# A change to a kernel

A Trainium2 kernel in raw Bass. Each change is traced through the code before it is run; then its result is given, and at the end why.

## The inputs

From the reference program:

~~~python
kernel_name = 'mk_xattn_ffn_d1_seqx_r8_5ab14e'
~~~

The reference program's inputs, by name, type and shape:

~~~text
x: float32 [4, 256, 256]
itok_BxS_13_99985: int32 [4, 256]
ctx_2048: float32 [4, 256, 256]
L0_ffn_gate_W_packed: int32 [2048, 128]
L0_ffn_gate_scales: float32 [2048, 8]
L0_ffn_up_W_packed: int32 [2048, 128]
L0_ffn_up_scales: float32 [2048, 8]
L0_ffn_down_W_packed: int32 [256, 1024]
L0_ffn_down_scales: float32 [256, 64]
~~~

## The kernel

This version passes the check below.

~~~python
import concourse.bass as bass
from concourse import mybir
from contextlib import ExitStack
P = 128
TOKENS, D = 1024, 256
TT = TOKENS // P
KT = D // P
CHUNK = 512
CT = CHUNK // P
E = 4
EF = E * 256
QI = E * KT
EI = 2 * QI
PER_EXPERT = 12500 // E
EPS = 1e-5
WARM_UP = 10
N = 2048
NT = N // P
NPAIR = NT // 2
BLOCK = 32
FP4_SHIFT = 64.0
EARLY = 2
LATE = NPAIR - EARLY
H_AT = {6: 2, 7: 3, 15: 4, 16: 5}
W_AT = {8: 0, 9: 1, 12: 2, 13: 3}
STATS_AT = {2: (1, 0), 3: (1, 1), 10: (2, 0), 11: (2, 1)}
NORM_AT = {4: (1, 0), 5: (1, 1), 12: (2, 0), 13: (2, 1)}
MASK_AT = {4: 4, 5: 5, 6: 6, 7: 7}
DECODE_AT = {6: 0, 9: 1}
def xattn_ffn(nc, x, tok, ctx_w, gate_w, gate_s, up_w, up_s, down_w, down_s, out):
    fp32, f32r, bf16 = mybir.dt.float32, mybir.dt.float32r, mybir.dt.bfloat16
    i32, u16, fp8 = mybir.dt.int32, mybir.dt.uint16, mybir.dt.float8e4
    ALU, ACT = mybir.AluOpType, mybir.ActivationFunctionType
    ds = bass.ds
    stack = ExitStack()
    with stack:
        def sb(name, shape, dt):
            return stack.enter_context(nc.sbuf_tensor(name, shape, dt))
        def sem(name):
            return stack.enter_context(nc.semaphore(name))
        x_sb = sb("x_sb", [P, TT, D], fp32)
        ident = sb("ident", [P, P], fp32)
        neg_half = sb("neg_half", [P, TT], fp32)
        warm = sb("warm", [1, 2], fp32)
        stats = sb("stats", [P, TT, 6], fp32)
        mean_var = sb("mean_var", [P, TT, 2], fp32)
        var = sb("var", [P, TT], fp32)
        rstd = sb("rstd", [P, TT], fp32)
        ctx_sb = sb("ctx_sb", [P, TT * D], fp32)
        def all_masks(words):
            return words.bitcast(bf16).rearrange("p (j e t) -> p j e t", j=CT, e=E)
        d_pk = sb("d_pk", [P, KT * N // 2], i32)
        words = CT * E * P // 2
        small = d_pk[0:TT, words:]
        below = small[:, 0:2 * P].bitcast(fp32).rearrange("j (k t) -> j k t", k=2)
        mask_row = small[:, 2 * P:4 * P].bitcast(bf16).rearrange("j (e t) -> j e t", e=E)
        pick = small[:, 4 * P:8 * P].bitcast(bf16).rearrange("k (j t) -> k j t", j=TT)
        mask = (all_masks(d_pk[:, 0:words]), all_masks(ctx_sb[:, 0:words]))
        outT_sb = ctx_sb[:, 0:KT * CHUNK].rearrange("p (h t) -> p h t", h=KT)
        h_sb = sb("h_sb", [P, CT, D], fp32)
        cT_hi = sb("cT_hi", [P, KT, EF], f32r)
        cT_lo = sb("cT_lo", [P, KT, EF], f32r)
        hT_hi = sb("hT_hi", [P, KT, TOKENS], f32r)
        hT_lo = sb("hT_lo", [P, KT, TOKENS], f32r)
        act_sb = sb("act_sb", [P, 2, CHUNK], fp32)
        zeros = act_sb[:, 0, 0:CHUNK // 2].bitcast(bf16)
        prod_sb = [sb("prod0", [P, CHUNK], fp32), sb("prod1", [P, CHUNK], fp32), None]
        prod_hi = sb("prod_hi", [P, 3, CHUNK], f32r)
        prod_lo = sb("prod_lo", [P, 3, CHUNK], f32r)
        gu_pk = sb("gu_pk", [P, 2, NT * 128], i32)
        gu_sc = sb("gu_sc", [P, 2, NPAIR, 16], fp32)
        d_sc = sb("d_sc", [P, KT * N // BLOCK], fp32)
        d_scx = sb("d_scx", [P, KT, 128], fp32)
        code_hi = sb("code_hi", [P, 512], u16)
        code_lh = sb("code_lh", [P, 512], u16)
        code_mag = sb("code_mag", [P, 512], u16)
        code_sgn = sb("code_sgn", [P, 512], u16)
        gu_code = sb("gu_code", [P, 512], u16)
        d_code = sb("d_code", [P, 256], u16)
        gu_nat = sb("gu_nat", [P, 2, 2, D], fp32)
        tok_sb = gu_nat[0:TT, 0, 0, 0:P].bitcast(i32)
        d_nat = sb("d_nat", [P, KT, 2, P], fp32)
        prod_sb[2] = d_nat[:, :, :, :].rearrange("p h i n -> p (h i n)")
        wgu_hi = sb("wgu_hi", [P, 2, KT, N], f32r)
        wgu_lo = sb("wgu_lo", [P, 2, KT, N], f32r)
        wd_hi = sb("wd_hi", [P, NT * D], f32r)
        wd_lo = sb("wd_lo", [P, NT * D], f32r)
        bank = [stack.enter_context(nc.psum_tensor(f"bank{b}", [P, 512], fp32)) for b in range(8)]
        ps_z = bank[0:2]
        ps_y = (bank[4:6], bank[2:4])
        ps_gate, ps_up, ps_o = (bank[0], bank[2]), (bank[1], bank[3]), bank[4:6]
        ps_h, ps_w = bank[6], bank[7]
        ps_mask = bank[4:6] + bank[2:4] + bank[2:4] * 2
        ps_out = (bank[6], bank[7])
        s_tok = sem("s_tok")
        s_x, s_ctx = [sem("s_x0"), sem("s_x1"), sem("s_x2")], [sem("s_ctx0"), sem("s_ctx1")]
        s_gusc, s_dsc = sem("s_gusc"), sem("s_dsc")
        s_gupk, s_dpk = [sem("s_gupk0"), sem("s_gupk1")], sem("s_dpk")
        s_out = [sem(f"s_out{n}") for n in range(4)]
        warm_ok = sem("warm_ok")
        pick_ok, ident_ok, pow_ok = sem("pick_ok"), sem("ident_ok"), sem("pow_ok")
        scales_ok = sem("scales_ok")
        mask_step, mask_rows = sem("mask_step"), sem("mask_rows")
        mask_ps, mask_ok = sem("mask_ps"), sem("mask_ok")
        ln_step = sem("ln_step")
        var_ready = sem("var_ready")
        rstd_ready = sem("rstd_ready")
        cT_ps, cT_hi_ok, cT_lo_ok = sem("cT_ps"), sem("cT_hi_ok"), sem("cT_lo_ok")
        h_ready = sem("h_ready")
        h_ps, h_hi_ok, h_lo_ok = sem("h_ps"), sem("h_hi_ok"), sem("h_lo_ok")
        z_ready = sem("z_ready")
        silu_ready = sem("silu_ready")
        a_ready = sem("a_ready")
        am_ready = sem("am_ready")
        a_hi_ok, a_lo_ok = sem("a_hi_ok"), sem("a_lo_ok")
        y_done = sem("y_done")
        x1_ready = sem("x1_ready")
        gu_step, d_step = sem("gu_step"), sem("d_step")
        gu_codes, d_codes = sem("gu_codes"), sem("d_codes")
        gu_nat_ok, d_nat_ok = sem("gu_nat_ok"), sem("d_nat_ok")
        w_ps, w_hi_ok, w_lo_ok = sem("w_ps"), sem("w_hi_ok"), sem("w_lo_ok")
        gate_ready, up_ready = sem("gate_ready"), sem("up_ready")
        gelu_ready = sem("gelu_ready")
        inter_ready = sem("inter_ready")
        i_hi_ok, i_lo_ok = sem("i_hi_ok"), sem("i_lo_ok")
        o_ready = sem("o_ready")
        outT_ok = sem("outT_ok")
        out_ps = sem("out_ps")
        res_ready = sem("res_ready")
        def piece_gu_late(t, m):
            return 2 * EARLY + 3 * t + 1 + m
        def piece_d_early(t):
            return 2 * EARLY + 3 * t
        def piece_d_late(t):
            return 2 * EARLY + 2 * LATE + t
        def piece_d(t):
            return piece_d_early(t) if t < LATE else piece_d_late(t)
        def h_bank(piece):
            return ps_w if piece in (1, 3) else ps_h
        def gu_bank(m, piece):
            return ps_h if m == 1 and piece >= 2 * EARLY else ps_w
        def finished(batch, half):
            t0 = CT * (batch % 2)
            return slice(2 * half, 2 * half + 2) if batch == 0 else slice(t0, t0 + CT)
        x_v = x.rearrange("(j p) d -> p j d", p=P)
        out_v = out.rearrange("(j p) d -> p j d", p=P)
        chunk_cols = [slice(c * CHUNK, (c + 1) * CHUNK) for c in range(2)]
        block = stack.enter_context(nc.Block())
        @block.sync
        def _(sp):
            ctx_v = ctx_w.rearrange("(b p) c -> p b c", p=P)
            ctx_blocks = ctx_sb[:, :].rearrange("p (b c) -> p b c", b=TT)
            for half in range(2):
                tiles = slice(2 * half, 2 * half + 2)
                sp.dma_start(x_sb[:, tiles, :], x_v[:, tiles, :]).then_inc(s_x[half], 16)
            sp.dma_start(tok_sb[:, :], tok.rearrange("(j p) -> j p", p=P)).then_inc(s_tok, 16)
            for half in range(2):
                blocks = slice(CT * half, CT * half + CT)
                sp.dma_start(ctx_blocks[:, blocks, :], ctx_v[:, blocks, :]).then_inc(s_ctx[half], 16)
            sp.dma_start(x_sb[:, CT:TT, :], x_v[:, CT:TT, :]).then_inc(s_x[2], 16)
            for m, s in enumerate((gate_s, up_s)):
                sp.dma_start(gu_sc[:, m, :, :],
                             s.rearrange("(p g i) b -> p g (i b)", g=NPAIR, i=2)).then_inc(s_gusc, 16)
            sp.dma_start(d_sc[:, :].rearrange("p (h b) -> p h b", h=KT),
                         down_s.rearrange("(h p) b -> p h b", p=P)).then_inc(s_dsc, 16)
            for part in range(2):
                cols = slice(part * N // 2, (part + 1) * N // 2)
                for m, w in enumerate((gate_w, up_w)):
                    sp.dma_start(gu_pk[:, m, cols],
                                 w.rearrange("(p i) c -> p (i c)", i=NT)[:, cols]).then_inc(s_gupk[part], 16)
            sp.wait_ge(mask_ok, TT)
            sp.wait_ge(am_ready, QI)
            sp.dma_start(d_pk[:, :].rearrange("p (h c) -> p h c", h=KT),
                         down_w.rearrange("(h p) c -> p h c", p=P)).then_inc(s_dpk, 16)
            for n in range(4):
                sp.wait_ge(res_ready, n + 1)
                sp.dma_start(out_v[:, 2 * n:2 * n + 2, :], x_sb[:, 2 * n:2 * n + 2, :]).then_inc(s_out[n], 16)
            for n in range(4):
                sp.wait_ge(s_out[n], 16)
        @block.gpsimd
        def _(pool):
            nc.gpsimd.memset(zeros[:, :], 0.0).then_inc(warm_ok, 1)
            nc.gpsimd.memset(pick[:, :, :], 0.0).then_inc(pick_ok, 1)
            nc.gpsimd.memset(ident[:, :], 0.0).then_inc(ident_ok, 1)
            nc.gpsimd.memset(neg_half[:, :], -0.5).then_inc(pow_ok, 1)
            pool.wait_ge(pick_ok, 1)
            nc.gpsimd.affine_select(out=pick[:, :, :], in_=pick[:, :, :], compare_op=ALU.not_equal, fill=1.0,
                                    base=0, pattern=[[-1, TT], [0, P]], channel_multiplier=1).then_inc(pick_ok, 1)
            pool.wait_ge(ident_ok, 1)
            nc.gpsimd.affine_select(out=ident[:, :], in_=ident[:, :], compare_op=ALU.not_equal, fill=1.0,
                                    base=0, pattern=[[-1, P]], channel_multiplier=1).then_inc(ident_ok, 1)
            pool.wait_ge(pow_ok, 1)
            def inv_std(batch, half=1):
                pool.wait_ge(var_ready, half + 1 if batch == 0 else batch + 2)
                t = finished(batch, half)
                nc.gpsimd.tensor_tensor(rstd[:, t], var[:, t], neg_half[:, t], ALU.pow).then_inc(rstd_ready, 1)
            def masked(n):
                c, e = n // QI, n % QI // KT
                pool.wait_ge(a_ready, n + 1)
                if n % QI == 0:
                    pool.wait_ge(mask_ok, CT * (c + 1))
                item = prod_sb[n % 3][:, :].rearrange("p (j t) -> p j t", j=CT)
                nc.gpsimd.tensor_tensor(item, item, mask[c][:, :, e, :],
                                        ALU.mult).then_inc(am_ready, 1)
            def dequant_gu(g):
                pool.wait_ge(gu_codes, g + 1)
                for m in range(2):
                    nc.gpsimd.tensor_tensor(
                        gu_nat[:, m, :, :].rearrange("p i (b c) -> p (i b) c", c=BLOCK),
                        gu_code[:, 256 * m:256 * (m + 1)].bitcast(fp8).rearrange("p (b c) -> p b c", c=BLOCK),
                        gu_sc[:, m, g, :].unsqueeze(2).to_broadcast([P, 16, BLOCK]),
                        ALU.mult).then_inc(gu_nat_ok, 1)
            def dequant_d(g):
                pool.wait_ge(d_codes, g + 1)
                nc.gpsimd.tensor_tensor(
                    d_nat[:, :, :, :].rearrange("p h i q -> p h q i"),
                    d_code[:, :].bitcast(fp8).rearrange("p (h q i) -> p h q i", h=KT, i=2),
                    d_scx[:, :, :].unsqueeze(3).to_broadcast([P, KT, P, 2]),
                    ALU.mult).then_inc(d_nat_ok, 1)
            def lo_inter(n, u):
                pool.wait_ge(i_hi_ok, n + 1)
                nc.gpsimd.tensor_tensor(prod_lo[:, 1 - u, :], prod_sb[1 - u][:, :], prod_hi[:, 1 - u, :].bitcast(fp32),
                                        ALU.subtract).then_inc(i_lo_ok, 1)
            inv_std(0, 0)
            inv_std(0, 1)
            masked(0)
            masked(1)
            masked(2)
            pool.wait_ge(s_gusc, 32)
            nc.gpsimd.tensor_scalar(gu_sc[:, :, :, :].rearrange("p m g b -> p (m g b)"),
                                    gu_sc[:, :, :, :].rearrange("p m g b -> p (m g b)"),
                                    FP4_SHIFT, 1.0, ALU.mult, ALU.mult).then_inc(scales_ok, 1)
            pool.wait_ge(s_dsc, 16)
            nc.gpsimd.tensor_scalar(d_scx[:, :, :].rearrange("p h (b s) -> p (h b) s", s=2),
                                    d_sc[:, :].unsqueeze(2).to_broadcast([P, KT * N // BLOCK, 2]),
                                    FP4_SHIFT, 1.0, ALU.mult, ALU.mult).then_inc(scales_ok, 1)
            pool.wait_ge(scales_ok, 2)
            for n in range(3, EI):
                masked(n)
                if n in DECODE_AT:
                    dequant_gu(DECODE_AT[n])
                if n in (3, 11):
                    inv_std(n // QI + 1)
            dequant_d(0)
            for t in range(NPAIR):
                if t < LATE:
                    dequant_gu(t + EARLY)
                lo_inter(2 * t, 0)
                if t + 1 < NPAIR:
                    dequant_d(t + 1)
                lo_inter(2 * t + 1, 1)
                if t == 1:
                    inv_std(3)
            with pool.Fori(NPAIR, 2 * NPAIR) as t:
                for u in range(2):
                    lo_inter(2 * t + u, u)
        def products(psum, terms, first=True, last=True):
            n = 0
            for w_hi, w_lo, m_hi, m_lo in terms:
                for w, m in ((w_hi, m_hi), (w_hi, m_lo), (w_lo, m_hi)):
                    mm = nc.tensor.matmul(psum, w, m, start=first and n == 0,
                                          stop=last and n == 3 * len(terms) - 1, skip_group_check=True)
                    n += 1
            return mm
        @block.tensor
        def _(pe):
            def spread_mask(j):
                if j >= CT:
                    pe.wait_ge(mask_ok, j - 1)
                nc.tensor.matmul(ps_mask[j][:, :], pick[:, j, :], mask_row[:, :, :],
                                 start=True, stop=True).then_inc(mask_ps, 1)
            def transpose_h(piece, psum, taken=None):
                pe.wait_ge(h_ready, CT * (piece // 2 + 1))
                if taken is not None:
                    pe.wait_ge(h_lo_ok, taken)
                for j in range(CT):
                    mm = nc.tensor.transpose(psum[:, j * P:(j + 1) * P],
                                             h_sb[:, j, piece % 2 * P:(piece % 2 + 1) * P], ident[:, :])
                mm.then_inc(h_ps, 1)
            def transpose_gu(g, m, piece):
                psum = gu_bank(m, piece)
                if piece:
                    pe.wait_ge(w_lo_ok, piece - 1 if psum is ps_h else piece)
                pe.wait_ge(gu_nat_ok, 2 * g + m + 1)
                for kt in range(KT):
                    for i in range(2):
                        c = (2 * kt + i) * P
                        mm = nc.tensor.transpose(psum[:, c:c + P], gu_nat[:, m, i, kt * P:(kt + 1) * P],
                                                 ident[:, :])
                mm.then_inc(w_ps, 1)
            def transpose_d(g, piece):
                pe.wait_ge(w_lo_ok, piece - 1 if g and g <= LATE else piece)
                pe.wait_ge(d_nat_ok, g + 1)
                for i in range(2):
                    for hb in range(KT):
                        c = (2 * i + hb) * P
                        mm = nc.tensor.transpose(ps_w[:, c:c + P], d_nat[:, hb, i, :], ident[:, :])
                mm.then_inc(w_ps, 1)
            def expert_in(n):
                c, q = n // QI, n % QI
                if n >= 2:
                    pe.wait_ge(a_ready, n - 1)
                for kt in range(KT):
                    if n == QI:
                        pe.wait_ge(h_lo_ok, KT + kt + 1)
                    mm = products(ps_z[n % 2][:, :],
                                  [(cT_hi[:, kt, q * P:(q + 1) * P], cT_lo[:, kt, q * P:(q + 1) * P],
                                    hT_hi[:, kt, chunk_cols[c]], hT_lo[:, kt, chunk_cols[c]])],
                                  first=kt == 0, last=kt == KT - 1)
                mm.then_inc(z_ready, 1)
            def first_expert_in():
                def part(w, m, kt, start=False, stop=False):
                    return nc.tensor.matmul(ps_z[0][:, :], w[:, kt, 0:P], m[:, kt, chunk_cols[0]],
                                            start=start, stop=stop)
                for kt in range(KT):
                    pe.wait_ge(cT_lo_ok, kt + 1)
                    pe.wait_ge(h_hi_ok, kt + 1)
                    part(cT_hi, hT_hi, kt, start=kt == 0)
                    part(cT_lo, hT_hi, kt)
                for kt in range(KT):
                    pe.wait_ge(h_lo_ok, kt + 1)
                    mm = part(cT_hi, hT_lo, kt, stop=kt == KT - 1)
                mm.then_inc(z_ready, 1)
            def expert_out(n):
                c, e, f = n // QI, n % QI // KT, n % KT
                pe.wait_ge(a_lo_ok, n + 1)
                for j in range(CT):
                    cols = slice(j * P, (j + 1) * P)
                    mm = products(ps_y[c][j // 2][:, j % 2 * D:(j % 2 + 1) * D],
                                  [(prod_hi[:, n % 3, cols], prod_lo[:, n % 3, cols],
                                    cT_hi[:, f, e * D:(e + 1) * D], cT_lo[:, f, e * D:(e + 1) * D])],
                                  first=n % QI == 0 and j % 2 == 0, last=n % QI == QI - 1)
                mm.then_inc(y_done, 1)
            def gate_up(n):
                c, i = n // NT, n % NT
                for m, (psum, ready) in enumerate(((ps_gate, gate_ready), (ps_up, up_ready))):
                    products(psum[n % 2][:, :],
                             [(wgu_hi[:, m, kt, i * P:(i + 1) * P], wgu_lo[:, m, kt, i * P:(i + 1) * P],
                               hT_hi[:, kt, chunk_cols[c]], hT_lo[:, kt, chunk_cols[c]]) for kt in range(KT)]
                             ).then_inc(ready, 1)
            def down(n):
                i, u = n % NT, 1 - n % 2
                w = [slice(i * D + hb * P, i * D + (hb + 1) * P) for hb in range(KT)]
                pe.wait_ge(i_hi_ok, n + 1)
                for hb in range(KT):
                    nc.tensor.matmul(ps_o[hb][:, :], wd_hi[:, w[hb]], prod_hi[:, u, :], start=i == 0, stop=False)
                    nc.tensor.matmul(ps_o[hb][:, :], wd_lo[:, w[hb]], prod_hi[:, u, :], start=False, stop=False)
                pe.wait_ge(i_lo_ok, n + 1)
                for hb in range(KT):
                    mm = nc.tensor.matmul(ps_o[hb][:, :], wd_hi[:, w[hb]], prod_lo[:, u, :], start=False,
                                          stop=i == NT - 1)
                    if i == NT - 1:
                        mm.then_inc(o_ready, 1)
            def transpose_out(c):
                pe.wait_ge(outT_ok, KT * (c + 1))
                for pair in range(2):
                    for j in range(2):
                        for hb in range(KT):
                            t = (2 * pair + j) * P
                            mm = nc.tensor.transpose(ps_out[pair][:, (2 * j + hb) * P:(2 * j + hb + 1) * P],
                                                     outT_sb[:, hb, t:t + P], ident[:, :])
                    mm.then_inc(out_ps, 1)
            pe.wait_ge(warm_ok, 1)
            for n in range(WARM_UP):
                nc.tensor.matmul(bank[6][:, :], zeros[:, 0:P], zeros[:, :], start=True, stop=True)
            pe.wait_ge(ident_ok, 2)
            def transpose_c(half):
                pe.wait_ge(s_ctx[half], 16)
                for kt in range(KT):
                    for b in range(4):
                        r = (4 * half + b) * D + kt * P
                        mm = nc.tensor.transpose(bank[2 * half + kt][:, b * P:(b + 1) * P],
                                                 ctx_sb[:, r:r + P], ident[:, :])
                    mm.then_inc(cT_ps, 1)
            transpose_c(0)
            for j in range(CT):
                pe.wait_ge(h_ready, j + 1)
                for kt, psum in enumerate((ps_h, ps_w)):
                    mm = nc.tensor.transpose(psum[:, j * P:(j + 1) * P],
                                             h_sb[:, j, kt * P:(kt + 1) * P], ident[:, :])
                    if j == CT - 1:
                        mm.then_inc(h_ps, 1)
            first_expert_in()
            pe.wait_ge(pick_ok, 2)
            pe.wait_ge(mask_rows, 1)
            for j in range(CT):
                spread_mask(j)
            expert_in(1)
            for n in range(2, EI):
                if n == QI // 2:
                    pe.wait_ge(cT_lo_ok, 4)
                expert_in(n)
                if n == 2:
                    pe.wait_ge(mask_ok, CT)
                    transpose_c(1)
                if n in H_AT:
                    transpose_h(H_AT[n], h_bank(H_AT[n]), taken=H_AT[n] if H_AT[n] > 3 else 2)
                if n >= 3:
                    expert_out(n - 3)
                if n in MASK_AT:
                    if n == min(MASK_AT):
                        pe.wait_ge(cT_lo_ok, 4)
                    spread_mask(MASK_AT[n])
                if n in W_AT:
                    transpose_gu(W_AT[n] // 2, W_AT[n] % 2, W_AT[n])
            expert_out(EI - 3)
            expert_out(EI - 2)
            transpose_h(H_AT[EI], ps_h, taken=H_AT[EI])
            expert_out(EI - 1)
            pe.wait_ge(h_lo_ok, 6)
            pe.wait_ge(w_lo_ok, 2)
            pe.wait_ge(a_ready, EI)
            for t in range(NPAIR):
                if t > 0:
                    pe.wait_ge(w_lo_ok, 2 * (t + 1) if t < EARLY else piece_gu_late(t - EARLY, 1) + 1)
                gate_up(2 * t)
                transpose_d(t, piece_d(t))
                if t > 0:
                    down(2 * t - 1)
                if t == 0:
                    pe.wait_ge(x1_ready, 4)
                if t == NPAIR - 1:
                    transpose_h(6, ps_h)
                    pe.wait_ge(w_lo_ok, piece_d(t) + 1)
                    transpose_h(7, ps_w)
                gate_up(2 * t + 1)
                if t < LATE:
                    transpose_gu(t + EARLY, 0, piece_gu_late(t, 0))
                else:
                    pe.wait_ge(w_lo_ok, piece_d(t) + 1)
                down(2 * t)
                if t < LATE:
                    transpose_gu(t + EARLY, 1, piece_gu_late(t, 1))
            pe.wait_ge(h_lo_ok, 8)
            for n in range(NT, 2 * NT):
                gate_up(n)
                if n == NT + 1:
                    transpose_out(0)
                down(n - 1)
            down(2 * NT - 1)
            transpose_out(1)
        @block.scalar
        def _(act):
            def hi_part(dst, src):
                return nc.scalar.activation(dst, src, ACT.Copy)
            def take_mask(j):
                act.wait_ge(mask_ps, j + 1)
                nc.scalar.copy(mask[j // CT][:, j % CT, :, :].rearrange("p e t -> p (e t)"),
                               ps_mask[j][:, :]).then_inc(mask_ok, 1)
            def hi_h(piece, psum):
                act.wait_ge(h_ps, piece + 1)
                hi_part(hT_hi[:, piece % 2, chunk_cols[piece // 2 % 2]], psum[:, :]).then_inc(h_hi_ok, 1)
            def silu(n):
                act.wait_ge(z_ready, n + 1)
                nc.scalar.activation(act_sb[:, n % 2, :], ps_z[n % 2][:, :], ACT.Silu).then_inc(silu_ready, 1)
            def hi_a(n):
                act.wait_ge(am_ready, n + 1)
                if n >= 3:
                    act.wait_ge(y_done, n - 2)
                hi_part(prod_hi[:, n % 3, :], prod_sb[n % 3][:, :]).then_inc(a_hi_ok, 1)
            def hi_gu(g, m, piece, psum=ps_w):
                act.wait_ge(w_ps, piece + 1)
                hi_part(wgu_hi[:, m, :, ds(g * D, D)],
                        psum[:, :].rearrange("p (k n) -> p k n", k=KT)).then_inc(w_hi_ok, 1)
            def hi_d(g, piece):
                act.wait_ge(w_ps, piece + 1)
                hi_part(wd_hi[:, ds(g * 2 * D, 2 * D)], ps_w[:, :]).then_inc(w_hi_ok, 1)
            def gelu(n, u):
                act.wait_ge(gate_ready, n + 1)
                nc.scalar.activation(act_sb[:, u, :], ps_gate[u][:, :],
                                     ACT.Gelu_apprx_tanh).then_inc(gelu_ready, 1)
            def hi_inter(n, u):
                act.wait_ge(inter_ready, n + 1)
                hi_part(prod_hi[:, 1 - u, :], prod_sb[1 - u][:, :]).then_inc(i_hi_ok, 1)
            def take_out(c):
                act.wait_ge(o_ready, KT * c + 1)
                nc.scalar.copy(outT_sb[:, 0, :], ps_o[0][:, :]).then_inc(outT_ok, 1)
            act.wait_ge(pow_ok, 1)
            nc.scalar.activation(warm[:, 0:1], neg_half[0:1, 0:1], ACT.Silu)
            def hi_c(half, kt):
                act.wait_ge(cT_ps, 2 * half + kt + 1)
                hi_part(cT_hi[:, kt, half * 512:half * 512 + 512], bank[2 * half + kt][:, :]).then_inc(cT_hi_ok, 1)
            hi_c(0, 0)
            hi_c(0, 1)
            hi_h(0, ps_h)
            hi_h(1, ps_w)
            silu(0)
            for j in range(CT):
                take_mask(j)
            silu(1)
            hi_a(0)
            for n in range(2, EI):
                silu(n)
                if n in H_AT:
                    hi_h(H_AT[n], h_bank(H_AT[n]))
                if n == 2:
                    hi_c(1, 0)
                hi_a(n - 1)
                if n == 2:
                    hi_c(1, 1)
                if n in MASK_AT:
                    take_mask(MASK_AT[n])
                if n in W_AT:
                    hi_gu(W_AT[n] // 2, W_AT[n] % 2, W_AT[n])
            hi_a(EI - 1)
            hi_h(H_AT[EI], ps_h)
            nc.scalar.activation(warm[:, 1:2], neg_half[0:1, 0:1], ACT.Gelu_apprx_tanh)
            def chunk0_pair(t, early, last=False):
                gelu(2 * t, 0)
                hi_d(t, piece_d_early(t) if early else piece_d_late(t))
                hi_inter(2 * t, 0)
                if last:
                    hi_h(6, ps_h)
                    hi_h(7, ps_w)
                gelu(2 * t + 1, 1)
                if early:
                    hi_gu(t + EARLY, 0, piece_gu_late(t, 0))
                hi_inter(2 * t + 1, 1)
                if early:
                    hi_gu(t + EARLY, 1, piece_gu_late(t, 1), ps_h)
            with act.Fori(0, LATE) as t:
                chunk0_pair(t, True)
            with act.Fori(LATE, NPAIR - 1) as t:
                chunk0_pair(t, False)
            chunk0_pair(NPAIR - 1, False, last=True)
            gelu(NT, 0)
            hi_inter(NT, 0)
            take_out(0)
            gelu(NT + 1, 1)
            hi_inter(NT + 1, 1)
            with act.Fori(NPAIR + 1, 2 * NPAIR) as t:
                for u in range(2):
                    gelu(2 * t + u, u)
                    hi_inter(2 * t + u, u)
            take_out(1)
        @block.vector
        def _(dve):
            tt, ts, stt = nc.vector.tensor_tensor, nc.vector.tensor_scalar, nc.vector.scalar_tensor_tensor
            def lo_part(dst, src, hi):
                return tt(dst, src, hi.bitcast(fp32), ALU.subtract)
            def ln_stats(batch, half):
                t0, base = CT * (batch % 2), 8 * batch
                for j in range(t0 + 2 * half, t0 + 2 * half + 2):
                    nc.vector.bn_stats(stats[:, j, :], x_sb[:, j, :]).then_inc(ln_step, 1)
                dve.wait_ge(ln_step, base + 4 * half + 2)
                for j in range(t0 + 2 * half, t0 + 2 * half + 2):
                    nc.vector.bn_aggr(mean_var[:, j, :], stats[:, j, :]).then_inc(ln_step, 1)
                if batch == 0 or half == 1:
                    dve.wait_ge(ln_step, base + 4 * half + 4)
                    tiles = finished(batch, half)
                    ts(var[:, tiles], mean_var[:, tiles, 1], EPS, None, ALU.add).then_inc(var_ready, 1)
            def normalise(batch, half):
                dve.wait_ge(rstd_ready, half + 1 if batch == 0 else batch + 2)
                for k in (2 * half, 2 * half + 1):
                    j = CT * (batch % 2) + k
                    ts(h_sb[:, k, :], x_sb[:, j, :], mean_var[:, j, 0:1], rstd[:, j:j + 1],
                       ALU.subtract, ALU.mult).then_inc(h_ready, 1)
            def lo_h(piece, psum):
                dve.wait_ge(h_hi_ok, piece + 1)
                kt, cols = piece % 2, chunk_cols[piece // 2 % 2]
                lo_part(hT_lo[:, kt, cols], psum[:, :], hT_hi[:, kt, cols]).then_inc(h_lo_ok, 1)
            def gated(n):
                if n >= 3:
                    dve.wait_ge(a_lo_ok, n - 2)
                dve.wait_ge(silu_ready, n + 1)
                tt(prod_sb[n % 3][:, :], act_sb[:, n % 2, :], ps_z[n % 2][:, :], ALU.mult).then_inc(a_ready, 1)
            def lo_a(n):
                dve.wait_ge(a_hi_ok, n + 1)
                lo_part(prod_lo[:, n % 3, :], prod_sb[n % 3][:, :], prod_hi[:, n % 3, :]).then_inc(a_lo_ok, 1)
            def residual1(c, pair):
                dve.wait_ge(y_done, QI * (c + 1))
                tiles = slice(CT * c + 2 * pair, CT * c + 2 * pair + 2)
                tt(x_sb[:, tiles, :], x_sb[:, tiles, :],
                   ps_y[c][pair][:, :].rearrange("p (j d) -> p j d", j=2), ALU.add).then_inc(x1_ready, 1)
            def decode(pk, n, shape, out_code, step, done, g):
                def v(tensor):
                    return tensor[:, 0:n].rearrange(shape[0], **shape[1])
                nib_hi, nib = v(code_hi), v(code_lh)
                shl, land, lor = ALU.logical_shift_left, ALU.bitwise_and, ALU.bitwise_or
                ts(nib_hi, pk, 4, 0x0f00, shl, land).then_inc(step, 1)
                dve.wait_ge(step, 4 * g + 1)
                stt(nib, pk, 0x000f, nib_hi, land, lor).then_inc(step, 1)
                dve.wait_ge(step, 4 * g + 2)
                ts(code_mag[:, 0:n], code_lh[:, 0:n], 2, 0x1c1c, shl, land).then_inc(step, 1)
                ts(code_sgn[:, 0:n], code_lh[:, 0:n], 4, 0x8080, shl, land).then_inc(step, 1)
                dve.wait_ge(step, 4 * g + 4)
                tt(out_code, code_mag[:, 0:n], code_sgn[:, 0:n], lor).then_inc(done, 1)
            gu_half = gu_pk[:, :, :].bitcast(u16).rearrange("p m (g c two) -> p m g c two", g=NPAIR, two=2)
            d_half = d_pk[:, :].bitcast(u16).rearrange("p (h q g two) -> p h g q two", h=KT, g=NPAIR, two=2)
            def decode_gu(g):
                decode(gu_half[:, :, ds(g, 1), :, 0], 512, ("p (m o c) -> p m o c", dict(m=2, o=1)),
                       gu_code[:, :], gu_step, gu_codes, g)
            def decode_d(g):
                decode(d_half[:, :, ds(g, 1), :, 0], 256, ("p (h o q) -> p h o q", dict(h=KT, o=1)),
                       d_code[:, :], d_step, d_codes, g)
            def lo_gu(g, m, piece, psum=ps_w):
                dve.wait_ge(w_hi_ok, piece + 1)
                cols = ds(g * D, D)
                lo_part(wgu_lo[:, m, :, cols], psum[:, :].rearrange("p (k n) -> p k n", k=KT),
                        wgu_hi[:, m, :, cols]).then_inc(w_lo_ok, 1)
            def lo_d(g, piece):
                dve.wait_ge(w_hi_ok, piece + 1)
                cols = ds(g * 2 * D, 2 * D)
                lo_part(wd_lo[:, cols], ps_w[:, :], wd_hi[:, cols]).then_inc(w_lo_ok, 1)
            for half in range(2):
                dve.wait_ge(s_x[half], 16)
                ln_stats(0, half)
            dve.wait_ge(s_tok, 16)
            for k in range(2):
                ts(below[:, k, :], tok_sb[:, :], float((k + 2) * PER_EXPERT), None,
                   ALU.is_lt).then_inc(mask_step, 1)
            ts(mask_row[:, 0, :], tok_sb[:, :], float(PER_EXPERT), None, ALU.is_lt)
            ts(mask_row[:, 3, :], tok_sb[:, :], float(3 * PER_EXPERT), None, ALU.is_ge)
            normalise(0, 0)
            normalise(0, 1)
            def lo_c(half, kt):
                dve.wait_ge(cT_hi_ok, 2 * half + kt + 1)
                cols = slice(half * 512, half * 512 + 512)
                lo_part(cT_lo[:, kt, cols], bank[2 * half + kt][:, :], cT_hi[:, kt, cols]).then_inc(cT_lo_ok, 1)
            for kt in range(KT):
                lo_c(0, kt)
            for kt, psum in enumerate((ps_h, ps_w)):
                lo_h(kt, psum)
            dve.wait_ge(mask_step, 2)
            for k in range(2):
                op = stt(mask_row[:, k + 1, :], tok_sb[:, :], float((k + 1) * PER_EXPERT), below[:, k, :],
                         ALU.is_ge, ALU.mult)
            op.then_inc(mask_rows, 1)
            gated(0)
            dve.wait_ge(s_x[2], 16)
            dve.wait_ge(s_gupk[0], 32)
            for n in range(1, EI):
                gated(n)
                if n in H_AT:
                    lo_h(H_AT[n], h_bank(H_AT[n]))
                if n == 2:
                    lo_c(1, 0)
                lo_a(n - 1)
                if n == 2:
                    lo_c(1, 1)
                if n in W_AT:
                    lo_gu(W_AT[n] // 2, W_AT[n] % 2, W_AT[n])
                if n in DECODE_AT:
                    decode_gu(DECODE_AT[n])
                if n in (9, 10):
                    residual1(0, n - 9)
                if n == 10:
                    dve.wait_ge(x1_ready, 2)
                if n in STATS_AT:
                    ln_stats(*STATS_AT[n])
                if n in NORM_AT:
                    normalise(*NORM_AT[n])
            dve.wait_ge(s_dpk, 16)
            decode_d(0)
            lo_a(EI - 1)
            lo_h(H_AT[EI], ps_h)
            dve.wait_ge(s_gupk[1], 32)
            def multiply(n, u):
                dve.wait_ge(gelu_ready, n + 1)
                dve.wait_ge(up_ready, n + 1)
                tt(prod_sb[1 - u][:, :], act_sb[:, u, :], ps_up[u][:, :], ALU.mult).then_inc(inter_ready, 1)
            def chunk0_pair(t, early, first=False, last=False):
                if first:
                    residual1(1, 0)
                    residual1(1, 1)
                if early:
                    decode_gu(t + EARLY)
                multiply(2 * t, 0)
                lo_d(t, piece_d_early(t) if early else piece_d_late(t))
                if not last:
                    decode_d(t + 1)
                else:
                    lo_h(6, ps_h)
                    lo_h(7, ps_w)
                multiply(2 * t + 1, 1)
                if early:
                    lo_gu(t + EARLY, 0, piece_gu_late(t, 0))
                    lo_gu(t + EARLY, 1, piece_gu_late(t, 1), ps_h)
            chunk0_pair(0, True, first=True)
            dve.wait_ge(x1_ready, 4)
            ln_stats(3, 0)
            chunk0_pair(1, True)
            ln_stats(3, 1)
            chunk0_pair(2, True)
            normalise(3, 0)
            normalise(3, 1)
            with dve.Fori(3, LATE) as t:
                chunk0_pair(t, True)
            with dve.Fori(LATE, NPAIR - 1) as t:
                chunk0_pair(t, False)
            chunk0_pair(NPAIR - 1, False, last=True)
            def take_out(c):
                dve.wait_ge(o_ready, KT * c + 2)
                nc.vector.tensor_copy(outT_sb[:, 1, :], ps_o[1][:, :]).then_inc(outT_ok, 1)
            def residual2(c):
                for pair in range(2):
                    n = 2 * c + pair
                    tiles = slice(2 * n, 2 * n + 2)
                    dve.wait_ge(out_ps, n + 1)
                    tt(x_sb[:, tiles, :], x_sb[:, tiles, :],
                       ps_out[pair][:, :].rearrange("p (j h) -> p j h", j=2), ALU.add).then_inc(res_ready, 1)
            multiply(NT, 0)
            take_out(0)
            multiply(NT + 1, 1)
            residual2(0)
            with dve.Fori(NPAIR + 1, 2 * NPAIR) as t:
                for u in range(2):
                    multiply(2 * t + u, u)
            take_out(1)
            residual2(1)
_IN = [("x", (TOKENS, D), "float32"), ("itok_BxS_13_99985", (TOKENS,), "int32"), ("ctx_2048", (EF, D), "float32"),
       ("L0_ffn_gate_W_packed", (N, D // 2), "int32"), ("L0_ffn_gate_scales", (N, D // BLOCK), "float32"),
       ("L0_ffn_up_W_packed", (N, D // 2), "int32"), ("L0_ffn_up_scales", (N, D // BLOCK), "float32"),
       ("L0_ffn_down_W_packed", (D, N // 2), "int32"), ("L0_ffn_down_scales", (D, N // BLOCK), "float32")]
def kernel(**inputs):
    import numpy as np
    import concourse.bacc as bacc
    from concourse.bass_utils import run_bass_kernel_spmd
    nc = bacc.Bacc("TRN2", target_bir_lowering=False, num_devices=1)
    arrays, args = {}, []
    for name, shape, dtype in _IN:
        a = np.ascontiguousarray(inputs[name]).reshape(shape)
        arrays[f"in_{name}"] = a
        args.append(nc.dram_tensor(f"in_{name}", a.shape, mybir.dt.from_np(a.dtype), kind="ExternalInput").ap())
    args.append(nc.dram_tensor("out_x", (TOKENS, D), mybir.dt.float32, kind="ExternalOutput").ap())
    xattn_ffn(nc, *args)
    result = run_bass_kernel_spmd(nc, [arrays], core_ids=[0])
    return result.results[0]["out_x"].reshape(4, 256, 256)
~~~

## The check

Each version is built for the chip and then run in the instruction-level simulator with its race detector on. The run must end, and the outputs must be finite and agree with the reference within bounds. A version can fail by a data race, a semaphore race, a deadlock, NaN or inf, wrong values, a read of memory that it has not written, or a refusal by the build. The simulator fills memory that was never written with NaN and refuses most reads of bytes that still belong to an earlier tile. The race detector takes semaphore waits and drains, with what follows from them, as order. Queue order serves between TensorE's matmuls and transposes, except in the row-tile case below; on another engine it does not order a compute instruction's write after an earlier compute instruction's read, whatever the distance. It also counts as data races, when nothing orders them, two engines on one PSUM bank and 32-partition quadrant, reads included; two matmuls from different row tiles of one tiling mode into one bank and quadrant; and two Pool instructions in which different Q7 cores both read or both write the same 16 partitions, the cores being counted from each operand's start partition. A wait on an engine's compute instruction covers its earlier compute instructions. Most reads of SBUF or PSUM bytes last written under another tensor's name are refused, padding included.

## Change 1, to the kernel above

~~~diff
--- before.py
+++ after.py
@@ -123,6 +123,7 @@
         gelu_ready = sem("gelu_ready")
         inter_ready = sem("inter_ready")
         i_hi_ok, i_lo_ok = sem("i_hi_ok"), sem("i_lo_ok")
+        last_lo_ok = sem("last_lo_ok")
         o_ready = sem("o_ready")
         outT_ok = sem("outT_ok")
         out_ps = sem("out_ps")
@@ -251,9 +252,10 @@
                 lo_inter(2 * t + 1, 1)
                 if t == 1:
                     inv_std(3)
-            with pool.Fori(NPAIR, 2 * NPAIR) as t:
+            with pool.Fori(NPAIR, 2 * NPAIR - 1) as t:
                 for u in range(2):
                     lo_inter(2 * t + u, u)
+            lo_inter(2 * NT - 2, 0)
         def products(psum, terms, first=True, last=True):
             n = 0
             for w_hi, w_lo, m_hi, m_lo in terms:
@@ -351,9 +353,23 @@
                                           stop=i == NT - 1)
                     if i == NT - 1:
                         mm.then_inc(o_ready, 1)
+            def last_down():
+                halves = [slice(h * CHUNK // 2, (h + 1) * CHUNK // 2) for h in range(2)]
+                w = [slice((NT - 1) * D + hb * P, (NT - 1) * D + (hb + 1) * P) for hb in range(KT)]
+                for h, cols in enumerate(halves):
+                    pe.wait_ge(i_hi_ok, 2 * NT + h)
+                    for hb in range(KT):
+                        for wd in (wd_hi, wd_lo):
+                            nc.tensor.matmul(ps_o[hb][:, cols], wd[:, w[hb]], prod_hi[:, 0, cols],
+                                             start=False, stop=False, skip_group_check=True)
+                for h, cols in enumerate(halves):
+                    pe.wait_ge(last_lo_ok, h + 1)
+                    for hb in range(KT):
+                        nc.tensor.matmul(ps_o[hb][:, cols], wd_hi[:, w[hb]], prod_lo[:, 0, cols], start=False,
+                                         stop=True, skip_group_check=True).then_inc(o_ready, 1)
             def transpose_out(c):
-                pe.wait_ge(outT_ok, KT * (c + 1))
                 for pair in range(2):
+                    pe.wait_ge(outT_ok, KT if c == 0 else KT + KT * (pair + 1))
                     for j in range(2):
                         for hb in range(KT):
                             t = (2 * pair + j) * P
@@ -437,7 +453,7 @@
                 if n == NT + 1:
                     transpose_out(0)
                 down(n - 1)
-            down(2 * NT - 1)
+            last_down()
             transpose_out(1)
         @block.scalar
         def _(act):
@@ -472,9 +488,18 @@
             def hi_inter(n, u):
                 act.wait_ge(inter_ready, n + 1)
                 hi_part(prod_hi[:, 1 - u, :], prod_sb[1 - u][:, :]).then_inc(i_hi_ok, 1)
-            def take_out(c):
-                act.wait_ge(o_ready, KT * c + 1)
+            def take_out():
+                act.wait_ge(o_ready, 1)
                 nc.scalar.copy(outT_sb[:, 0, :], ps_o[0][:, :]).then_inc(outT_ok, 1)
+            def last_item():
+                halves = [slice(h * CHUNK // 2, (h + 1) * CHUNK // 2) for h in range(2)]
+                gelu(2 * NT - 1, 1)
+                for h, cols in enumerate(halves):
+                    act.wait_ge(inter_ready, 2 * NT + h)
+                    hi_part(prod_hi[:, 0, cols], prod_sb[0][:, cols]).then_inc(i_hi_ok, 1)
+                for h, cols in enumerate(halves):
+                    act.wait_ge(o_ready, KT * (h + 1) + 1)
+                    nc.scalar.copy(outT_sb[:, 0, cols], ps_o[0][:, cols]).then_inc(outT_ok, 1)
             act.wait_ge(pow_ok, 1)
             nc.scalar.activation(warm[:, 0:1], neg_half[0:1, 0:1], ACT.Silu)
             def hi_c(half, kt):
@@ -495,9 +520,8 @@
                     hi_h(H_AT[n], h_bank(H_AT[n]))
                 if n == 2:
                     hi_c(1, 0)
+                    hi_c(1, 1)
                 hi_a(n - 1)
-                if n == 2:
-                    hi_c(1, 1)
                 if n in MASK_AT:
                     take_mask(MASK_AT[n])
                 if n in W_AT:
@@ -525,14 +549,16 @@
             chunk0_pair(NPAIR - 1, False, last=True)
             gelu(NT, 0)
             hi_inter(NT, 0)
-            take_out(0)
+            take_out()
             gelu(NT + 1, 1)
             hi_inter(NT + 1, 1)
-            with act.Fori(NPAIR + 1, 2 * NPAIR) as t:
+            with act.Fori(NPAIR + 1, 2 * NPAIR - 1) as t:
                 for u in range(2):
                     gelu(2 * t + u, u)
                     hi_inter(2 * t + u, u)
-            take_out(1)
+            gelu(2 * NT - 2, 0)
+            hi_inter(2 * NT - 2, 0)
+            last_item()
         @block.vector
         def _(dve):
             tt, ts, stt = nc.vector.tensor_tensor, nc.vector.tensor_scalar, nc.vector.scalar_tensor_tensor
@@ -635,9 +661,8 @@
                     lo_h(H_AT[n], h_bank(H_AT[n]))
                 if n == 2:
                     lo_c(1, 0)
+                    lo_c(1, 1)
                 lo_a(n - 1)
-                if n == 2:
-                    lo_c(1, 1)
                 if n in W_AT:
                     lo_gu(W_AT[n] // 2, W_AT[n] % 2, W_AT[n])
                 if n in DECODE_AT:
@@ -689,9 +714,21 @@
             with dve.Fori(LATE, NPAIR - 1) as t:
                 chunk0_pair(t, False)
             chunk0_pair(NPAIR - 1, False, last=True)
-            def take_out(c):
-                dve.wait_ge(o_ready, KT * c + 2)
+            def take_out():
+                dve.wait_ge(o_ready, 2)
                 nc.vector.tensor_copy(outT_sb[:, 1, :], ps_o[1][:, :]).then_inc(outT_ok, 1)
+            def last_item():
+                halves = [slice(h * CHUNK // 2, (h + 1) * CHUNK // 2) for h in range(2)]
+                dve.wait_ge(gelu_ready, 2 * NT)
+                dve.wait_ge(up_ready, 2 * NT)
+                for cols in halves:
+                    tt(prod_sb[0][:, cols], act_sb[:, 1, cols], ps_up[1][:, cols], ALU.mult).then_inc(inter_ready, 1)
+                for h, cols in enumerate(halves):
+                    dve.wait_ge(i_hi_ok, 2 * NT + h)
+                    lo_part(prod_lo[:, 0, cols], prod_sb[0][:, cols], prod_hi[:, 0, cols]).then_inc(last_lo_ok, 1)
+                for h, cols in enumerate(halves):
+                    dve.wait_ge(o_ready, KT * (h + 1) + 2)
+                    nc.vector.tensor_copy(outT_sb[:, 1, cols], ps_o[1][:, cols]).then_inc(outT_ok, 1)
             def residual2(c):
                 for pair in range(2):
                     n = 2 * c + pair
@@ -700,13 +737,14 @@
                     tt(x_sb[:, tiles, :], x_sb[:, tiles, :],
                        ps_out[pair][:, :].rearrange("p (j h) -> p j h", j=2), ALU.add).then_inc(res_ready, 1)
             multiply(NT, 0)
-            take_out(0)
+            take_out()
             multiply(NT + 1, 1)
             residual2(0)
-            with dve.Fori(NPAIR + 1, 2 * NPAIR) as t:
+            with dve.Fori(NPAIR + 1, 2 * NPAIR - 1) as t:
                 for u in range(2):
                     multiply(2 * t + u, u)
-            take_out(1)
+            multiply(2 * NT - 2, 0)
+            last_item()
             residual2(1)
 _IN = [("x", (TOKENS, D), "float32"), ("itok_BxS_13_99985", (TOKENS,), "int32"), ("ctx_2048", (EF, D), "float32"),
        ("L0_ffn_gate_W_packed", (N, D // 2), "int32"), ("L0_ffn_gate_scales", (N, D // BLOCK), "float32"),
~~~

### Trace

**Step 1. Hunks in order.**
- A new semaphore `last_lo_ok`.
- Pool: the `Fori` ends at `2 * NPAIR - 1`, then `lo_inter(2 * NT - 2, 0)`. Item 31 leaves Pool.
- PE: new `last_down()`, in column halves, writing `ps_o` (banks 4 and 5) and incrementing `o_ready` four times.
- PE: `transpose_out` waits on `outT_ok` per pair. `last_down()` replaces `down(2 * NT - 1)`.
- ACT: `take_out()` serves chunk 0 only; `last_item()` does the gelu, two hi halves and two copies of `ps_o[0]`. `hi_c(1, 1)` moves before `hi_a(1)`. The loop is shortened and item 30 written out.
- DVE: the mirror image, with `last_item()` doing multiply halves, lo halves and `ps_o[1]` copies. `lo_c(1, 1)` moves before `lo_a(1)`.

**Step 2. Trip counts.** NT = 16, NPAIR = 8. Pool's loop covers t = 8..14, so n = 16..29, and then n = 30. ACT and DVE loops cover t = 9..14, so n = 18..29, then 30, then 31 in halves. PE's loop runs `gate_up(31)` and then `down(30)`, followed by `last_down()`. Every item from 16 to 31 appears once on each engine that handles it, and for item 31 the DVE takes over the lo part.

**Step 3. Semaphore totals for item 31.** After item 30, `inter_ready` = 31, `i_hi_ok` = 31, `gelu_ready` = 31. The DVE halves raise `inter_ready` to 32 and 33, and ACT waits for `2 * NT + h` = 32 and 33. ACT raises `i_hi_ok` to 32 and 33; PE and DVE wait for 32 and 33. `last_lo_ok` goes 1, 2, and PE waits for `h + 1`. Each of these counters has a single incrementing engine, so the counts have one meaning. `down(30)` still waits for `i_lo_ok` 31, which Pool reaches at its item 30.

**Step 4. Moved `hi_c(1, 1)` and `lo_c(1, 1)`: a cycle?** At n = 2 PE runs `expert_in(2)`, waits for `mask_ok` 4, then issues `transpose_c(1)` in full, bringing `cT_ps` to 4. Nothing before that needs `hi_a(1)` or `lo_a(1)`: `expert_in(2)` needs `a_ready` 1 only. The first `expert_out` comes at n = 3. ACT and DVE therefore both get through, and the counts of `cT_hi_ok` and `cT_lo_ok` keep their order. No cycle arises.

**Step 5. Reuse of the half buffers.** Does DVE overwrite `prod_sb[0]` while Pool's `lo_inter(29)` still reads it? DVE waits `up_ready` 32, set by `gate_up(31)`. PE queues this behind `down(29)`, which waited for `i_lo_ok` 30. That covers the Pool reads, and ACT's `hi_inter(29)` precedes them. PE's reads of `prod_hi[:, 0]` and `prod_lo[:, 0]` in `down(29)` are also covered, since a wait on a PE instruction covers its earlier ones. ACT inherits the order through `inter_ready` 32. `act_sb[:, 1]` is ordered by `gelu_ready` 32. `outT_sb` was last read by `transpose_out(0)`, long before PE's `o_ready` 3. These buffers are in order.

**Step 6. Operand rules and accumulation.** The halves are 256 fp32 columns starting at column 0 or 256, inside one bank. `start=False` continues the group opened at i = 0, whose first matmul covered all 512 columns, so the written bits are set in both halves. Each half receives hi·hi, lo·hi and hi·lo. The values are complete.

**Step 7. `ps_o` readers against PE.** In `last_down` the lo loop runs: h = 0 writes bank 4 columns 0:256 (`o_ready` 3), bank 5 columns 0:256 (4); then `pe.wait_ge(last_lo_ok, 2)`; h = 1 writes bank 4 columns 256:512 (5), bank 5 columns 256:512 (6).

ACT's `act.wait_ge(o_ready, KT * (h + 1) + 1)` gives 3 for h = 0, followed by the copy `ps_o[0][:, cols]` from bank 4 columns 0:256. Is that read ordered with PE's h = 1 write to bank 4? PE's only wait in between is `last_lo_ok` 2, incremented by DVE's second `lo_part`. That depends on `i_hi_ok` 33, which ACT raises before its copies. PE waits for no `outT_ok` until `transpose_out(1)`, after all of `last_down`. ACT's wait for 3 does not cover the write that makes 5.

The byte ranges are disjoint, yet the Trainium skill's PSUM page says a PE write and a ScalarE or VectorE read in one bank and quadrant collide even at different columns, with no arbitration. The output covers all 128 partitions, so every quadrant is shared. The DVE has the same fault: it waits for `o_ready` 4, then reads bank 5 columns 0:256 while PE's h = 1 write to bank 5 is not held back. Two pairs of unordered accesses on one bank follow, on every schedule.

**Step 8. `outT_ok` in `transpose_out(1)`.** After chunk 0 the value is 2. Pair 0 waits for `KT + KT * 1` = 4, meant as ACT half 0 plus DVE half 0. ACT half 1 also increments it and waits only for `o_ready` 5; nothing makes it wait for DVE half 0. ACT's two copies alone can bring it to 4, and PE would then read `outT_sb[:, 1, 0:256]` before DVE has written it. Different increments can meet that wait, so this is a semaphore race as well, later in the program. Pair 1's wait for 6 needs all four increments.

**Step 9. Other PSUM neighbours.** DVE reads `ps_up[1]` (bank 3) in halves after `up_ready` 32, and PE does not write bank 3 again. ACT's `gelu(31)` reads bank 2 after `gate_ready` 32. `transpose_out(1)` writes banks 6 and 7, whose chunk 0 readers ran in `residual2(0)`, earlier in DVE order than the DVE increments PE has waited on. These hold.

**Step 10. Weighing.** Two faults stand. The bank conflict on banks 4 and 5 between PE's second-half matmuls and the first-half copies is met first in program order, and no semaphore chain orders it. The ambiguous wait on `outT_ok` comes afterwards. The forecast is a failure as a data race through a PSUM bank conflict, with a semaphore race as the runner-up.

Verdict before the run: it fails with a data race (chance of passing: 3 in 100).

### Result

The version failed with a data race.

~~~text
PsumBankConflict: PSUM bank conflict (core 0): Activation READ(bank4) and the earlier PE WRITE(bank4) both use PSUM bank 4, partitions 0-31, and nothing orders them: the earlier instruction is PE instruction #1039 and engine Activation is only synchronized with PE instructions through #1037.
Prior Instruction I-1470 :  PE Matmult wait:S[last_lo_ok]>=2 out=[dt.float32@bank4_set+256:[[512, 128], [1, 256]]] in=[dt.float32r@prod_lo_set+256:[[1536, 128], [1, 256]], dt.float32r@wd_hi_set+3840:[[4096, 128], [1, 128]]] start_tensor_calc=False stop_tensor_calc=True tile_size=(128, 128) tile_position=(0, 0)  update:S[o_ready]++1
Current Instruction I-1736 : ACT TensorCopy wait:S[o_ready]>=3 out=[dt.float32@ctx_sb_set:[[2048, 128], [1, 256]]] in=[dt.float32@bank4_set:[[512, 128], [1, 256]]]  update:S[outT_ok]++1
~~~

## Trying a fix

Step 7 found it: I-1736 is ACT's half-0 copy, admitted by `o_ready` 3 (PE #1037), and I-1470 is PE #1039, the half-1 write to bank4. A repair must finish each bank before its copies. Step 8's `outT_ok` ambiguity gets a separate DVE count.

~~~diff
--- before.py
+++ after.py
@@ -124,5 +124,5 @@
         inter_ready = sem("inter_ready")
         i_hi_ok, i_lo_ok = sem("i_hi_ok"), sem("i_lo_ok")
-        last_lo_ok = sem("last_lo_ok")
+        last_lo_ok, last_out_ok = sem("last_lo_ok"), sem("last_out_ok")
         o_ready = sem("o_ready")
         outT_ok = sem("outT_ok")
@@ -370,5 +370,7 @@
             def transpose_out(c):
                 for pair in range(2):
-                    pe.wait_ge(outT_ok, KT if c == 0 else KT + KT * (pair + 1))
+                    pe.wait_ge(outT_ok, KT if c == 0 else KT + pair + 1)
+                    if c == 1:
+                        pe.wait_ge(last_out_ok, pair + 1)
                     for j in range(2):
                         for hb in range(KT):
@@ -499,5 +501,5 @@
                     hi_part(prod_hi[:, 0, cols], prod_sb[0][:, cols]).then_inc(i_hi_ok, 1)
                 for h, cols in enumerate(halves):
-                    act.wait_ge(o_ready, KT * (h + 1) + 1)
+                    act.wait_ge(o_ready, 2 * KT + 1)
                     nc.scalar.copy(outT_sb[:, 0, cols], ps_o[0][:, cols]).then_inc(outT_ok, 1)
             act.wait_ge(pow_ok, 1)
@@ -728,6 +730,6 @@
                     lo_part(prod_lo[:, 0, cols], prod_sb[0][:, cols], prod_hi[:, 0, cols]).then_inc(last_lo_ok, 1)
                 for h, cols in enumerate(halves):
-                    dve.wait_ge(o_ready, KT * (h + 1) + 2)
-                    nc.vector.tensor_copy(outT_sb[:, 1, cols], ps_o[1][:, cols]).then_inc(outT_ok, 1)
+                    dve.wait_ge(o_ready, 2 * KT + 2)
+                    nc.vector.tensor_copy(outT_sb[:, 1, cols], ps_o[1][:, cols]).then_inc(last_out_ok, 1)
             def residual2(c):
                 for pair in range(2):
~~~

ACT now starts on bank 4 at `o_ready` 5 and DVE on bank 5 at 6, each after PE's last write there. For chunk 1, `outT_ok` goes 3, 4 from ACT alone and `last_out_ok` 1, 2 from DVE alone, so each transpose pair waits for its own two copies. No cycle arises, because PE finishes `last_down` without either count. A hidden fault elsewhere in the tail is the remaining risk, and it looks small. Chance of passing: 93 in 100.

The patched version stopped with an error in the simulator.

~~~text
RuntimeError: Attempt to read from psum tensor bank4 but that data is in the middle of an accumulation group. 
~~~

### A second try, on top of the first

No bank conflict is reported now; a fault it hid shows. The message names bank4 but no instruction. Chunk 0's copy had already succeeded, so likely ACT's copy in `last_item` met it. For chunk 1, `down(NT)` opens the group over all 512 columns without `skip_group_check`. `last_down` replaced the full-width closing matmul of `down(2 * NT - 1)` by two 256-column ones with `skip_group_check=True`; likely these do not close the tracked group. The same holds for bank 5. The repair must close the group in the form in which it was opened. Since every copy already waits for its finished bank, the closing low product can be one checked, full-width matmul per bank. The hi products, DVE's low parts, the copies and the transposes stay divided. PE then adds two to `o_ready`, reaching 3 and 4.

~~~diff
--- before.py
+++ after.py
@@ -363,9 +363,8 @@
                             nc.tensor.matmul(ps_o[hb][:, cols], wd[:, w[hb]], prod_hi[:, 0, cols],
                                              start=False, stop=False, skip_group_check=True)
-                for h, cols in enumerate(halves):
-                    pe.wait_ge(last_lo_ok, h + 1)
-                    for hb in range(KT):
-                        nc.tensor.matmul(ps_o[hb][:, cols], wd_hi[:, w[hb]], prod_lo[:, 0, cols], start=False,
-                                         stop=True, skip_group_check=True).then_inc(o_ready, 1)
+                pe.wait_ge(last_lo_ok, 2)
+                for hb in range(KT):
+                    nc.tensor.matmul(ps_o[hb][:, :], wd_hi[:, w[hb]], prod_lo[:, 0, :], start=False,
+                                     stop=True).then_inc(o_ready, 1)
             def transpose_out(c):
                 for pair in range(2):
@@ -501,5 +500,5 @@
                     hi_part(prod_hi[:, 0, cols], prod_sb[0][:, cols]).then_inc(i_hi_ok, 1)
                 for h, cols in enumerate(halves):
-                    act.wait_ge(o_ready, 2 * KT + 1)
+                    act.wait_ge(o_ready, KT + 1)
                     nc.scalar.copy(outT_sb[:, 0, cols], ps_o[0][:, cols]).then_inc(outT_ok, 1)
             act.wait_ge(pow_ok, 1)
@@ -730,5 +729,5 @@
                     lo_part(prod_lo[:, 0, cols], prod_sb[0][:, cols], prod_hi[:, 0, cols]).then_inc(last_lo_ok, 1)
                 for h, cols in enumerate(halves):
-                    dve.wait_ge(o_ready, 2 * KT + 2)
+                    dve.wait_ge(o_ready, KT + 2)
                     nc.vector.tensor_copy(outT_sb[:, 1, cols], ps_o[1][:, cols]).then_inc(last_out_ok, 1)
             def residual2(c):
~~~

The last matmul on each bank again has the width and the checked form of the one in `down`, so the group opened at item 16 closes before any copy. `o_ready` 3 follows PE's last write to bank 4 and 4 its last to bank 5, so the conflict stays cured. `last_lo_ok` 2 covers both low halves. The risk is that the unchecked half-width hi products disturb the simulator's group record; they ran without complaint before, which makes that unlikely. Chance of passing: 90 in 100.

The patched version passed the check.

The run confirms that conflict and group refusal are gone; the patched version was not run on a chip. It cures the fault but gives up PE's first-half low product before `last_lo_ok` 2 and ACT's first-half copy before it. "The repair must close the group in the form in which it was opened" is unproven: width and `skip_group_check` changed together. The `last_out_ok` split was not tested alone. For the bank conflict alone, "A repair must finish each bank before its copies" is stricter than the rule: PE's second-half low products could instead wait for the first-half copies, though the simulator might then have refused those copies inside the open group.

## Why change 1 failed

The check and the Trainium skill's PSUM page decide by bank and quadrant, not by columns. Before the change `down` made one full-width lo matmul per bank, its last write there, and `take_out` waited for it. A chip would be harmed when the accesses overlap: that page measured `PSUM_COLLISION` and wrong read data for a TensorE write against a ScalarE or VectorE read, disjoint columns included.

The second fault is of another kind. The simulator refuses a read of PSUM data that is in the middle of an accumulation group it holds open. In the version after the first try all products of item 31 for a bank were issued before its copies, and `o_ready` 5 and 6 covered them, so the sums were complete. The PSUM page says that hardware allows a synchronised read in the middle of a group and that `last_mm` has no observable effect; a chip would not be harmed there. The closing matmuls of the two tries differ in width and in `skip_group_check`; the runs do not say which of the two, or whether both together, kept the group open.

The trace in hindsight. Step 7 decided it, and the message names its ACT pair on bank 4. The bank 5 twin, DVE waiting for 4 against PE's write that makes 6, follows from the code; no message names it.

Step 8's second fault also follows from the code: ACT's two copies alone raise `outT_ok` from 2 to 4. No run reported it. The patched version does not have it, since in chunk 1 ACT alone raises `outT_ok` and DVE alone raises `last_out_ok`.

Step 6 holds for the written bits and the values, but it did not ask whether the simulator would count the group as closed after `last_down`. The first try's run stopped there.

Step 5 gives `gelu_ready` 32 for `act_sb[:, 1]`, which covers DVE's read; the overwrite is ordered by `gate_ready` 32 behind `down(29)`.

To carry over. When a PSUM result is split by columns so that evacuation can start early, check that every write of the producer to that whole bank and quadrant, not just to the columns read, is ordered with the read: either the reader's wait covers the write, or the write waits for the reader. Check too that the simulator's accumulation group is closed before the read.
